# Double-buffered residual and output rows, with the per-pass epilogue moved earlier on the Scalar and Vector engines

A Trainium2 kernel in raw Bass, reviewed for correctness before it was run.

## The reference

~~~python
import numpy as np
import jax
import jax.numpy as jnp
def _softmax(x, axis=-1):
    return jax.nn.softmax(x, axis=axis)
def _gelu(x):
    return jax.nn.gelu(x, approximate=True)
def _silu(x):
    return jax.nn.silu(x)
def _sigmoid(x):
    return jax.nn.sigmoid(x)
def _layernorm(x, axis=-1, eps=1e-5):
    m = jnp.mean(x, axis=axis, keepdims=True)
    v = jnp.var(x, axis=axis, keepdims=True)
    return (x - m) / jnp.sqrt(v + eps)
def _scatter_add(tgt, idx, src, axis=0):
    return tgt.at[idx].add(src)
def _segment_sum(src, seg, n):
    return jax.ops.segment_sum(src, seg, n)
kernel_name = 'mk_adj_resnorm_d1_adj_256_2992c4'
def setup_inputs(seed: int = 0):
    np.random.seed(seed)
    _w = jnp.asarray
    def _rec_inputs():
        import jax
        import jax.numpy as jnp
        _gk = jax.random.key(seed)
        x = -0.000929 + 1 * jax.random.normal(jax.random.fold_in(_gk, 1), (8192, 256), jnp.float32)
        _a = jax.random.bernoulli(jax.random.fold_in(_gk, 2), 0.000976562, (8192, 8192))
        _a = jnp.logical_or(_a, jnp.swapaxes(_a, -1, -2))
        _a = jnp.logical_or(_a, jnp.eye(8192, dtype=bool))
        adj = _a.astype(jnp.int32)
        return x, adj
    x, adj = _rec_inputs()
    def _L0_gnn_setup():
        import jax, jax.numpy as jnp
        import numpy as np
        N = 4096
        IN_F = 256
        OUT_F = 64
        HEADS = 4
        NEG_SLOPE = 0.2
        key = jax.random.key(seed)
        k1, k2, k3, k4 = jax.random.split(key, 4)
        x = jax.random.normal(k1, (N, IN_F), dtype=jnp.float32)
        W = jax.random.normal(k2, (HEADS, IN_F, OUT_F), dtype=jnp.float32) * (1.0 / np.sqrt(IN_F))
        a = jax.random.normal(k3, (HEADS, 2 * OUT_F), dtype=jnp.float32) * (1.0 / np.sqrt(2 * OUT_F))
        adj_matrix = jax.random.randint(k4, (N, N), 0, 2, dtype=jnp.int32)
        return {'x': x, 'W': W, 'a': a, 'adj_matrix': adj_matrix}
    _L0_gnn_all = _L0_gnn_setup()
    _L0_gnn_in = {k: v for k, v in _L0_gnn_all.items() if k in ('W', 'a', )}
    del _L0_gnn_all
    return {
        "x": x,
        "adj": adj,
        "L0_gnn_W": _L0_gnn_in["W"],
        "L0_gnn_a": _L0_gnn_in["a"],
    }
def reference(x, adj, L0_gnn_W, L0_gnn_a):
    import jax
    import jax.numpy as jnp
    def _L0_gnn_ref(x, W, a, adj_matrix):
        import jax, jax.numpy as jnp
        import numpy as np
        N = 4096
        IN_F = 256
        OUT_F = 64
        HEADS = 4
        NEG_SLOPE = 0.2
        heads, in_f, out_f = W.shape
        n = x.shape[0]
        xt = jnp.einsum('ni,hio->hno', x, W)
        src = jnp.einsum('hnf,hf->hn', xt, a[:, :out_f])
        dst = jnp.einsum('hnf,hf->hn', xt, a[:, out_f:])
        e = jax.nn.leaky_relu(src[:, :, None] + dst[:, None, :], NEG_SLOPE)
        mask = (adj_matrix > 0)[None, :, :]
        e = jnp.where(mask, e, -jnp.inf)
        attention = jax.nn.softmax(e, axis=2)
        h_prime = jnp.einsum('hij,hjf->hif', attention, xt)
        return h_prime.transpose(1, 0, 2).reshape(n, heads * out_f)
    x = _layernorm(x + _L0_gnn_ref(x, L0_gnn_W, L0_gnn_a, adj), axis=-1)
    return x
_drawn_inputs = setup_inputs
def setup_inputs(seed=0):
    import zlib
    import numpy as np
    out = dict(_drawn_inputs(seed))
    spreads = {}
    factors = {}
    for name, (base, spread) in spreads.items():
        noise = np.random.default_rng([zlib.crc32(name.encode()), seed]).standard_normal(out[name].shape)
        drawn = base * np.exp(spread * noise) if base else spread * noise
        out[name] = jnp.asarray(drawn.astype(out[name].dtype))
    for name, factor in factors.items():
        out[name] = (out[name] * factor).astype(out[name].dtype)
    return out
~~~

## The kernel before

This version passed the check below.

~~~python
import concourse.bass as bass
from concourse import mybir
from contextlib import ExitStack
def gat_residual_norm(nc: bass.Bass, x: bass.AP, adj: bass.AP, W: bass.AP, a: bass.AP, out: bass.AP):
    fp32 = mybir.dt.float32
    fp16 = mybir.dt.float16
    fp8 = mybir.dt.float8e5
    fp8e4 = mybir.dt.float8e4
    u32 = mybir.dt.uint32
    i32 = mybir.dt.int32
    i8 = mybir.dt.int8
    u8 = mybir.dt.uint8
    ALU = mybir.AluOpType
    ACT = mybir.ActivationFunctionType
    AX = mybir.AxisListType
    PE = [mybir.EngineType.PE]
    RMAX = bass.bass_isa.ReduceOp.max
    P = 128
    N, F = x.shape
    H, _, O = W.shape
    B = 4
    T = 8
    CW = B * P
    RW = T * P
    NG = N // CW
    NC = N // RW
    NP = NC * H
    R = N // P
    KF = F // P
    VO = O + 1
    HV = 4 * VO
    SV = B * HV
    WX = F + 2 * H
    NB = 4
    UN = 2 * NG
    HALF = NG // 2
    SLOPE = 0.2
    EPS = 1e-5
    LOW = 2.0 ** 14
    EDGE = (0x40404040, 0x04040404)
    assert N % RW == 0 and F == KF * P and H == 4 and H * O == F and NG % NB == 0
    ctx = ExitStack()
    with ctx:
        def sb(name, shape, dt):
            return ctx.enter_context(nc.sbuf_tensor(name, shape, dt))
        def sem(name):
            return ctx.enter_context(nc.semaphore(name))
        AT = sb("AT", [P, NG, B, 2, P], u32)
        raw = sb("raw", [P, 4, B, CW], i32)
        nat = sb("nat", [P, 2, CW, B], u8)
        d_all = sb("d_all", [P, R, H], fp32)
        ab = sb("ab", [P, R, H, 2], fp32)
        ident = sb("ident", [P, P], fp32)
        mx = sb("mx", [P, H], fp32)
        M = sb("M", [P, H], fp32)
        rden = sb("rden", [P, T], fp32)
        stats = sb("stats", [P, T, 6], fp32)
        mv = sb("mv", [P, T, 2], fp32)
        rstd = sb("rstd", [P, T], fp32)
        half = sb("half", [P, T], fp32)
        shift = sb("shift", [P, T], fp32)
        big = sb("big", [P, 24144], fp32)
        def words(start, n):
            return big[:, start:start + n]
        Vr = words(0, 8320).bitcast(fp16)
        sgn = words(8320, 4096).bitcast(i8).rearrange("p (n b i) -> p n b i", n=NB, b=B)
        y = words(12416, 2048).rearrange("p (t f) -> p t f", t=T)
        u = words(14464, 1040).rearrange("p (q v) -> p q v", v=VO)
        neg = words(16384, 4096).bitcast(fp8).rearrange("p (n b i) -> p n b i", n=NB, b=B)
        srow = words(20544, 2048).rearrange("p (n i) -> p n i", n=2)
        xt = words(0, R * F).rearrange("p (r h o) -> p r h o", h=H, o=O)
        Vst = [words(16384 + n * 2080, 2080).bitcast(fp16).rearrange("p (h b v) -> p h b v", h=H, b=B) for n in range(2)]
        Wx = words(20544, KF * WX).rearrange("p (k n) -> p k n", k=KF)
        aB = words(21072, H * 2 * O).rearrange("p (h n) -> p h n", h=H)
        prod = words(21584, KF * F).rearrange("p (k h o) -> p k h o", k=KF, h=H)
        sT = words(22096, H * P)[0:R, :].rearrange("r (h p) -> r h p", h=H)
        s_all, dM, tM, tN, tP, e2 = [words(22608 + n * R * H, R * H).rearrange("p (r h) -> p r h", h=H) for n in range(6)]
        e1 = dM
        late = AT[:, HALF:NG].rearrange("p g b s i -> p (g b s i)").bitcast(fp32)
        xg = [late[:, n * B * F:(n + 1) * B * F].rearrange("p (b f) -> p b f", b=B) for n in range(2)]
        xT = [late[:, (2 + n) * B * F:(3 + n) * B * F].rearrange("p (k b q) -> p k b q", k=KF, b=B) for n in range(2)]
        UW = B * H * VO
        U1 = [late[:, n * UW:(n + 1) * UW].rearrange("p (h b v) -> p h b v", b=B, h=H) for n in range(2)]
        U2 = [late[:, (2 + n) * UW:(3 + n) * UW].rearrange("p (h b v) -> p h b v", b=B, h=H) for n in range(2)]
        acc = ctx.enter_context(nc.psum_tensor("acc", [P, 6, 512], fp32))
        tp = ctx.enter_context(nc.psum_tensor("tp", [P, 2, 512], fp32))
        s_dram = nc.dram_tensor("s_rows", [H, N], fp32, kind="Internal").ap()
        v_dram = nc.dram_tensor("v_parts", [H, NG, P, SV], fp16, kind="Internal").ap()
        w_in = sem("w_in")
        a_in = sem("a_in")
        x_in = [sem("x_in0"), sem("x_in1")]
        ident_set = sem("ident_set")
        prod_done = sem("prod_done")
        wx_done = sem("wx_done")
        xTp_done = sem("xTp_done")
        xT_done = sem("xT_done")
        xt_done = sem("xt_done")
        xt_kept = sem("xt_kept")
        mx_done = sem("mx_done")
        M_done = sem("M_done")
        exp_in = sem("exp_in")
        exp_done = sem("exp_done")
        nd_done = sem("nd_done")
        scaled = sem("scaled")
        sTp_done = sem("sTp_done")
        sT_done = sem("sT_done")
        s_out = sem("s_out")
        U1_done = sem("U1_done")
        U2_done = sem("U2_done")
        hi_done = sem("hi_done")
        lo_done = sem("lo_done")
        v_out = [sem("v_out0"), sem("v_out1")]
        v_in = [sem(f"v_in{g}") for g in range(NG)]
        raw_in = [sem(f"raw_in{k}") for k in range(4)]
        conv_done = sem("conv_done")
        tp_done = sem("tp_done")
        at_done = sem("at_done")
        row_in = [sem("row_in0"), sem("row_in1")]
        cmp_done = sem("cmp_done")
        sgn_done = sem("sgn_done")
        pos_done = sem("pos_done")
        neg_done = sem("neg_done")
        sums_done = sem("sums_done")
        part_done = sem("part_done")
        low_done = sem("low_done")
        u_done = sem("u_done")
        wu_done = sem("wu_done")
        join_done = sem("join_done")
        rden_done = sem("rden_done")
        tr_done = sem("tr_done")
        added = sem("added")
        res_in = sem("res_in")
        stats_done = sem("stats_done")
        mv_done = sem("mv_done")
        pow_done = sem("pow_done")
        shift_done = sem("shift_done")
        norm_done = sem("norm_done")
        out_done = sem("out_done")
        pe_passed = sem("pe_passed")
        pool_passed = sem("pool_passed")
        dve_passed = sem("dve_passed")
        block = ctx.enter_context(nc.Block())
        adj_v = adj.rearrange("(c p t) (g w) -> c g p t w", p=P, t=B, w=CW)
        x_v = x.rearrange("(g b p) f -> g p b f", p=P, b=B)
        res_v = x.rearrange("(c t p) f -> c p t f", p=P, t=T)
        out_v = out.rearrange("(c t p) f -> c p t f", p=P, t=T)
        s_v = s_dram.rearrange("h (c w) -> h c w", w=RW)
        sgnu = sgn.bitcast(u8)
        pos = sgn.bitcast(fp8)
        natw = [nat[:, n].rearrange("p w t -> p (w t)").bitcast(fp32) for n in range(2)]
        dflat = d_all[:, :, :].rearrange("p r h -> p (r h)")
        def word(t, n):
            return t[:, n].rearrange("p b i -> p (b i)").bitcast(u32)
        def edges(g):
            return AT[:, g].rearrange("p b s i -> p (b s i)")
        def xt_of(g):
            return xt[:, bass.ds(g * B, B)].rearrange("p b h o -> p h b o")
        def e_row(e, g):
            return e[:, bass.ds(g * B, B), :].rearrange("p b h -> p h b")
        def e_of(e, g):
            return e_row(e, g).unsqueeze(3).broadcast_to([P, H, B, O])
        def V_part(n, part):
            return Vst[n].rearrange("p h b v -> p (h b) v")[:, :, part * VO:(part + 1) * VO]
        def rows_of(U):
            return U.rearrange("p h b v -> p (h b) v")
        def slot(t, cd):
            q = t * 2 + cd
            return q // 3, (q % 3) * 2 * VO
        PIECES = ((0, 6), (6, 12), (12, 15), (15, 16))
        PART_OF_ROWS = (0, 0, 0, 1, 1, 1, 2, 2)
        def acc_piece(piece, part):
            q0, q1 = PIECES[piece]
            n = min(3, q1 - q0)
            v = acc[:, q0 // 3:(q1 + 2) // 3, 0:n * 2 * VO].rearrange("p k (s n) -> p k s n", s=n)
            return v[:, :, :, part * VO:(part + 1) * VO]
        def u_piece(piece):
            q0, q1 = PIECES[piece]
            n = min(3, q1 - q0)
            return u[:, q0:q1, :].rearrange("p (k s) v -> p k s v", s=n)
        def scalar_blocks(g):
            return B - g % 2
        def made_at(first, s):
            if not first:
                return [s // 2] if s % 2 == 0 else []
            if s < NG:
                return [k - UN for k in range(NG, UN) if (k - NG) * 2 // 3 == s]
            return [k for k in range(UN) if k * 3 // 2 == s - NG]
        def kept_at(first, after_first, s):
            if first:
                return [k for z in range(max(0, s - 2), s - 1) for k in made_at(True, z)]
            if s < 3:
                return [k - UN for z in range(s + 4 * NG - (2 if after_first else 3), s + 4 * NG - (1 if after_first else 2))
                        if z < 4 * NG for k in made_at(after_first, z)]
            return made_at(False, s - 3)
        @block.sync
        def _(sp):
            for k in range(KF):
                sp.dma_start(Wx[:, k, 0:F].rearrange("p (h o) -> p h o", h=H),
                             W[:, k * P:(k + 1) * P, :].rearrange("h p o -> p h o")).then_inc(w_in, 16)
            sp.dma_start(aB, a.rearrange("(q h) n -> q h n", q=1).broadcast_to([P, H, 2 * O])).then_inc(a_in, 16)
            def load(c, u):
                sp.wait_ge(conv_done, c * UN + u + 1)
                sp.dma_start(raw[:, u % 4], adj_v[2 * c + u % 2, u // 2]).then_inc(raw_in[u % 4], 16)
            with sp.Fori(0, NG // 4) as i:
                for n in range(4):
                    sp.wait_ge(xTp_done, 4 * i + n + 1)
                    sp.dma_start(xg[n % 2], x_v[4 * i + n]).then_inc(x_in[n % 2], 16)
                    sp.wait_ge(conv_done, 4 * i + n + 1)
                    sp.dma_start(raw[:, n], adj_v[n % 2, 2 * i + n // 2]).then_inc(raw_in[n], 16)
            for k in range(NG, NG + 4):
                load(0, k)
            def load_rows(c, h):
                sp.dma_start(srow[:, h % 2, :], s_v[h, c].partition_broadcast(P)).then_inc(row_in[h % 2], 16)
            def load_V(h, g):
                sp.dma_start(Vr[:, g * SV:(g + 1) * SV], v_dram[h, g]).then_inc(v_in[g], 16)
            sp.wait_ge(s_out, 16)
            load_rows(0, 0)
            with sp.Fori(0, HALF) as i:
                for n in range(2):
                    sp.wait_ge(lo_done, 2 * i + n + 3)
                    sp.dma_start(v_dram[:, 2 * i + n].rearrange("h p v -> p h v"),
                                 Vst[n].rearrange("p h b v -> p h (b v)")).then_inc(v_out[n], 16)
            sp.wait_ge(lo_done, NG + 2)
            sp.wait_ge(U2_done, 2 * NG)
            sp.wait_ge(hi_done, 2 * NG)
            for g in range(NG):
                sp.wait_ge(v_out[g % 2], 16 * (g // 2 + 2))
                load_V(0, g)
            def chunk(c, first=False, more=2):
                for h in range(H):
                    for g in range(NG):
                        s = h * NG + g
                        z = s - 2
                        if not (first and z < 0) and not (more == 0 and h == H - 1 and g >= 2):
                            sp.wait_ge(sums_done, 4 * NG * c + z + 5)
                            load_V((z // NG + 1) % H, z % NG)
                        if g == 3 and h < H - 1:
                            load_rows(c, h + 1)
                        if g == 3 and h == H - 1 and more:
                            load_rows(c + 1, 0)
                        for k in made_at(first, s):
                            ahead = (k + 4) // UN + 1
                            if ahead <= more:
                                load(c + ahead, (k + 4) % UN)
            chunk(0, first=True)
            with sp.Fori(1, NC - 2) as c:
                chunk(c)
            chunk(NC - 2, more=1)
            chunk(NC - 1, more=0)
        @block.gpsimd
        def _(pool):
            nc.gpsimd.memset(ident[:, :], 0.0).then_inc(ident_set, 1)
            pool.wait_ge(ident_set, 1)
            nc.gpsimd.affine_select(out=ident[:, :], in_=ident[:, :], compare_op=ALU.not_equal, fill=1.0,
                                    base=0, pattern=[[-1, P]], channel_multiplier=1).then_inc(ident_set, 1)
            nc.gpsimd.memset(half[:, :], -0.5).then_inc(ident_set, 1)
            pool.wait_ge(mx_done, 1)
            nc.gpsimd.partition_all_reduce(M[:, :], mx[:, :], P, RMAX).then_inc(M_done, 1)
            with pool.Fori(0, NG // 2) as i:
                for n in range(2):
                    g = 2 * i + n
                    pool.wait_ge(scaled, 2)
                    pool.wait_ge(lo_done, g + 1)
                    nc.gpsimd.tensor_tensor(out=U2[n][:, :, :, 0:O], in0=xt_of(g), in1=e_of(e2, g),
                                            op=ALU.mult).then_inc(U2_done, 1)
                    nc.gpsimd.tensor_copy(U2[n][:, :, :, O], e_row(e2, g)).then_inc(U2_done, 1)
            def load_res(c):
                pool.dma_start(y[:, :, :], res_v[c]).then_inc(res_in, 16)
            def deviation(c):
                pool.wait_ge(mv_done, c + 1)
                pool.sem_inc(pool_passed, 1)
                nc.gpsimd.tensor_scalar(rstd[:, :], mv[:, :, 1], EPS, None, ALU.add).then_inc(pow_done, 1)
                pool.wait_ge(pow_done, 2 * c + 1)
                nc.gpsimd.tensor_tensor(out=rstd[:, :], in0=rstd[:, :], in1=half[:, :], op=ALU.pow).then_inc(pow_done, 1)
                nc.gpsimd.tensor_scalar(shift[:, :], mv[:, :, 0], -1.0, None, ALU.mult).then_inc(shift_done, 1)
                pool.wait_ge(pow_done, 2 * c + 2)
                pool.wait_ge(shift_done, 2 * c + 1)
                nc.gpsimd.tensor_tensor(out=shift[:, :], in0=shift[:, :], in1=rstd[:, :], op=ALU.mult).then_inc(shift_done, 1)
            def store(c):
                pool.wait_ge(norm_done, T * c + T)
                pool.dma_start(out_v[c], y[:, :, :]).then_inc(out_done, 16)
            pool.wait_ge(lo_done, NG + 2)
            pool.wait_ge(U2_done, 2 * NG)
            load_res(0)
            def chunk(c):
                deviation(c - 1)
                store(c - 1)
                pool.wait_ge(out_done, 16 * c)
                load_res(c)
            with pool.Fori(1, NC) as c:
                chunk(c)
            deviation(NC - 1)
            store(NC - 1)
            pool.wait_ge(out_done, 16 * NC)
        @block.scalar
        def _(act):
            with act.Fori(0, NG // 2) as i:
                for n in range(2):
                    g = 2 * i + n
                    act.wait_ge(xTp_done, g + 3)
                    act.wait_ge(xt_done, g + 1)
                    nc.scalar.activation(xT[n].rearrange("p k b q -> p (k b q)"),
                                         acc[:, 0:2, :].rearrange("p k n -> p (k n)"), ACT.Copy).then_inc(xT_done, 1)
            act.wait_ge(sTp_done, 1)
            act.wait_ge(wx_done, 2)
            nc.scalar.activation(sT.rearrange("r h p -> r (h p)"), acc[0:R, 0, 0:H * P], ACT.Copy).then_inc(sT_done, 1)
            act.wait_ge(sT_done, 1)
            act.dma_start(s_dram.rearrange("h (r p) -> r h p", p=P), sT).then_inc(s_out, 16)
            act.wait_ge(exp_in, 4)
            nc.scalar.activation(e2, dM, ACT.Exp, scale=SLOPE).then_inc(exp_done, 1)
            act.wait_ge(exp_done, 1)
            nc.scalar.activation(e1, dM, ACT.Exp).then_inc(exp_done, 1)
            nc.scalar.activation(ab[:, :, :, 0], tN, ACT.Exp).then_inc(exp_done, 1)
            nc.scalar.activation(ab[:, :, :, 1], tP, ACT.Exp).then_inc(exp_done, 1)
            act.sem_inc(v_out[0], 16)
            act.sem_inc(v_out[1], 16)
            with act.Fori(0, NG // 2) as i:
                for n in range(2):
                    g = 2 * i + n
                    act.wait_ge(U1_done, 2 * g + 2)
                    act.wait_ge(U2_done, 2 * g + 2)
                    act.wait_ge(v_out[n], 16 * i + 16)
                    nc.scalar.activation(V_part(n, 0), rows_of(U1[n]), ACT.Copy, scale=1.0 / LOW).then_inc(hi_done, 1)
                    nc.scalar.activation(V_part(n, 2), rows_of(U2[n]), ACT.Copy, scale=1.0 / LOW).then_inc(hi_done, 1)
            def sign(g, h, b):
                r = (g * B + b) * H + h
                return nc.scalar.activation(sgn[:, g % NB, b, :], srow[:, h % 2, :], ACT.Sign,
                                            bias=dflat[:, r:r + 1], scale=-1.0)
            def low(p, part):
                if part < 2:
                    act.wait_ge(part_done, 2 * p + part + 1)
                else:
                    act.wait_ge(sums_done, (p + 1) * NG + 4)
                if part == 0:
                    act.wait_ge(added, p + 1)
                for piece in ((0,), (1,), (2, 3))[part]:
                    ins = nc.scalar.activation(u_piece(piece), acc_piece(piece, 1), ACT.Copy, scale=1.0 / LOW)
                ins.then_inc(low_done, 1)
            def normalise(c, ts):
                act.wait_ge(shift_done, 2 * c + 2)
                for t in ts:
                    nc.scalar.activation(y[:, t, :], y[:, t, :], ACT.Identity, bias=shift[:, t:t + 1],
                                         scale=rstd[:, t:t + 1]).then_inc(norm_done, 1)
            def chunk(c, first=False):
                for h in range(H):
                    p = c * H + h
                    act.wait_ge(row_in[h % 2], 32 * c + 16 * (h // 2 + 1))
                    for g in range(NG):
                        act.wait_ge(sums_done, p * NG + g + 1)
                        for b in range(scalar_blocks(g)):
                            ins = sign(g, h, b)
                            if b == scalar_blocks(g) - 1:
                                ins.then_inc(sgn_done, 1)
                            if g == 2 and b > 0 and not (first and h == 0):
                                low(p - 1, b - 1)
                        if g in (12, 13, 14, 15) and h == 0 and not first:
                            normalise(c - 1, (2 * g - 24, 2 * g - 23))
            act.wait_ge(nd_done, 1)
            act.wait_ge(lo_done, NG + 2)
            act.wait_ge(U2_done, 2 * NG)
            chunk(0, first=True)
            with act.Fori(1, NC) as c:
                chunk(c)
            for part in range(3):
                low(NP - 1, part)
            normalise(NC - 1, range(T))
        @block.vector
        def _(dve):
            dve.sem_inc(xTp_done, 2)
            dve.sem_inc(xt_done, 2)
            dve.sem_inc(conv_done, 4)
            dve.sem_inc(sums_done, 4)
            dve.sem_inc(neg_done, 4)
            dve.sem_inc(u_done, 3)
            dve.sem_inc(added, 1)
            dve.sem_inc(lo_done, 2)
            dve.sem_inc(xt_kept, 1)
            dve.sem_inc(at_done, 2)
            dve.sem_inc(tp_done, 2)
            dve.sem_inc(xT_done, 1)
            dve.wait_ge(w_in, 16 * KF)
            dve.wait_ge(a_in, 16)
            wv = Wx[:, :, 0:F].rearrange("p k (h o) -> p k h o", h=H)
            for n in range(2):
                for k in range(KF):
                    if n and k == 0:
                        dve.wait_ge(wx_done, 1)
                    nc.vector.tensor_tensor(out=prod[:, k], in0=wv[:, k], in1=aB[:, :, n * O:(n + 1) * O],
                                            op=ALU.mult).then_inc(prod_done, 1)
                dve.wait_ge(prod_done, KF * (n + 1))
                nc.vector.tensor_reduce(Wx[:, :, F + n * H:F + (n + 1) * H], prod, AX.X, ALU.add).then_inc(wx_done, 1)
            def leave(g):
                dve.wait_ge(xt_done, g + 3)
                nc.vector.tensor_copy(xt[:, bass.ds(g * B, B)].rearrange("p b h o -> p b (h o)"), acc[:, 2:2 + B, 0:F])
                nc.vector.tensor_copy(s_all[:, bass.ds(g * B, B), :], acc[:, 2:2 + B, F:F + H])
                nc.vector.tensor_copy(d_all[:, bass.ds(g * B, B), :], acc[:, 2:2 + B, F + H:WX]).then_inc(xt_kept, 1)
            def convert(k, u, plane):
                dve.wait_ge(raw_in[u % 4], 16 * (k // 4) + 16 if isinstance(k, int) else 4 * (k - u % 4) + 16)
                dve.wait_ge(tp_done, k + 1)
                dve.sem_inc(dve_passed, 1)
                to = nat[:, u % 2].rearrange("p (z w) t -> p z t w", z=2)
                of = raw[:, u % 4].rearrange("p t (z w) -> p z t w", z=2)
                if plane == 0:
                    nc.vector.tensor_scalar(to.bitcast(fp8e4), of, 0.0, 1.0, ALU.is_gt, ALU.add, saturate=False).then_inc(conv_done, 1)
                else:
                    nc.vector.tensor_scalar(to, of, 0.0, 59.0, ALU.is_gt, ALU.add).then_inc(conv_done, 1)
            def keep(k, u, plane, fresh=False, n=0, g=0):
                dve.wait_ge(tp_done, k + 3)
                if not fresh:
                    z = (g - u // 2) % NG
                    dve.wait_ge(pos_done if z == 0 else neg_done, n + 1 if z == 0 else n - z + 5)
                to = AT[:, u // 2, :, u % 2, :]
                of = tp[:, u % 2, :].bitcast(u32).rearrange("p (b i) -> p b i", b=B)
                if fresh:
                    nc.vector.tensor_scalar(to, of, EDGE[0], None, ALU.bitwise_and).then_inc(at_done, 1)
                else:
                    nc.vector.scalar_tensor_tensor(out=to, in0=to, scalar=EDGE[1 - plane], in1=of,
                                                   op0=ALU.bitwise_and, op1=ALU.bitwise_or).then_inc(at_done, 1)
            for g in range(NG):
                convert(g, g, 0)
                leave(g)
                if g:
                    keep(g - 1, g - 1, 0, fresh=True)
            dve.wait_ge(xt_kept, NG + 1)
            nc.vector.tensor_reduce(mx[:, :], d_all[:, :, :].rearrange("p r h -> p h r"), AX.X, ALU.max).then_inc(mx_done, 1)
            keep(NG - 1, NG - 1, 0, fresh=True)
            dve.wait_ge(M_done, 1)
            Mb = M[:, :].unsqueeze(1).broadcast_to([P, R, H])
            nc.vector.tensor_tensor(out=dM, in0=d_all[:, :, :], in1=Mb, op=ALU.subtract).then_inc(exp_in, 1)
            nc.vector.tensor_tensor(out=tM, in0=s_all, in1=Mb, op=ALU.add).then_inc(exp_in, 1)
            dve.wait_ge(exp_in, 2)
            nc.vector.tensor_scalar(dflat, dflat, -1.0, None, ALU.mult).then_inc(nd_done, 1)
            nc.vector.tensor_scalar(tN, tM, 1.0 - SLOPE, 0.0, ALU.mult, ALU.min).then_inc(exp_in, 1)
            nc.vector.tensor_scalar(tP, tM, SLOPE - 1.0, 0.0, ALU.mult, ALU.min).then_inc(exp_in, 1)
            dve.wait_ge(exp_done, 4)
            nc.vector.tensor_scalar(e1, e1, LOW, None, ALU.mult).then_inc(scaled, 1)
            nc.vector.tensor_scalar(e2, e2, LOW, None, ALU.mult).then_inc(scaled, 1)
            dve.wait_ge(scaled, 2)
            def table1(g, n):
                nc.vector.tensor_tensor(out=U1[n][:, :, :, 0:O], in0=xt_of(g), in1=e_of(e1, g), op=ALU.mult).then_inc(U1_done, 1)
                nc.vector.tensor_copy(U1[n][:, :, :, O], e_row(e1, g)).then_inc(U1_done, 1)
            def lows(g, n):
                dve.wait_ge(hi_done, 2 * g + 2)
                nc.vector.scalar_tensor_tensor(out=V_part(n, 1), in0=V_part(n, 0), scalar=-LOW, in1=rows_of(U1[n]),
                                               op0=ALU.mult, op1=ALU.add)
                nc.vector.scalar_tensor_tensor(out=V_part(n, 3), in0=V_part(n, 2), scalar=-LOW, in1=rows_of(U2[n]),
                                               op0=ALU.mult, op1=ALU.add).then_inc(lo_done, 1)
            table1(0, 0)
            with dve.Fori(0, HALF - 1) as i:
                table1(2 * i + 1, 1)
                lows(2 * i, 0)
                dve.wait_ge(lo_done, 2 * i + 3)
                table1(2 * i + 2, 0)
                lows(2 * i + 1, 1)
                dve.wait_ge(lo_done, 2 * i + 4)
            table1(NG - 1, 1)
            lows(NG - 2, 0)
            lows(NG - 1, 1)
            dve.wait_ge(lo_done, NG + 2)
            for n in range(2):
                dve.wait_ge(v_out[n], 16 * (HALF + 1))
            def compares(n, g, h):
                dve.wait_ge(sums_done, n + 1)
                for b in range(scalar_blocks(g), B):
                    r = (g * B + b) * H + h
                    ins = nc.vector.tensor_scalar(sgnu[:, g % NB, b, :], srow[:, h % 2, :], dflat[:, r:r + 1], 255.0,
                                                  ALU.is_gt, ALU.mult)
                ins.then_inc(cmp_done, 1)
            def masks_of(n, g, plane, cmps, kept):
                dve.wait_ge(at_done, kept)
                dve.wait_ge(cmp_done, cmps)
                dve.wait_ge(sgn_done, n + 1)
                nc.vector.scalar_tensor_tensor(out=word(sgn, g % NB), in0=word(sgn, g % NB), scalar=EDGE[plane], in1=edges(g),
                                               op0=ALU.bitwise_and, op1=ALU.bitwise_and).then_inc(pos_done, 1)
            def rest_of(n, g, plane, kept):
                dve.wait_ge(at_done, kept)
                dve.wait_ge(sums_done, n + 1)
                dve.wait_ge(pos_done, n + 1)
                nc.vector.scalar_tensor_tensor(out=word(neg, g % NB), in0=edges(g), scalar=EDGE[plane], in1=word(sgn, g % NB),
                                               op0=ALU.bitwise_and, op1=ALU.bitwise_xor).then_inc(neg_done, 1)
            def high(p, part):
                dve.wait_ge(low_done, 3 * p + part + 1)
                for piece in ((0,), (1,), (2, 3))[part]:
                    ins = nc.vector.tensor_tensor(out=u_piece(piece), in0=u_piece(piece), in1=acc_piece(piece, 0), op=ALU.add)
                ins.then_inc(u_done, 1)
            def weigh(p, ec, eh):
                dve.wait_ge(u_done, 3 * p + 6)
                w = ab[:, bass.ds(ec * T, T), eh, :]
                u4 = u.rearrange("p (t c) v -> p t c v", c=2)
                nc.vector.tensor_tensor(out=u4, in0=u4, in1=w.unsqueeze(3).broadcast_to([P, T, 2, VO]),
                                        op=ALU.mult).then_inc(wu_done, 1)
            def join(p):
                dve.wait_ge(wu_done, p + 1)
                u4 = u.rearrange("p (t c) v -> p t c v", c=2)
                nc.vector.tensor_tensor(out=u4[:, :, 0], in0=u4[:, :, 0], in1=u4[:, :, 1], op=ALU.add).then_inc(join_done, 1)
            def inverse(p):
                dve.wait_ge(join_done, p + 1)
                nc.vector.reciprocal(rden[:, :], u.rearrange("p (t c) v -> p t c v", c=2)[:, :, 0, O]).then_inc(rden_done, 1)
            def divide(p):
                dve.wait_ge(rden_done, p + 1)
                u4 = u.rearrange("p (t c) v -> p t c v", c=2)
                nc.vector.tensor_tensor(out=u4[:, :, 1, 0:O], in0=u4[:, :, 0, 0:O],
                                        in1=rden[:, :].unsqueeze(2).broadcast_to([P, T, O]), op=ALU.mult).then_inc(tr_done, 1)
            def add_on(p, ec, eh):
                dve.wait_ge(res_in, 16 * ec + 16)
                dve.wait_ge(tr_done, p + 1)
                u4 = u.rearrange("p (t c) v -> p t c v", c=2)
                yh = y[:, :, eh * O:(eh + 1) * O]
                nc.vector.tensor_tensor(out=yh, in0=yh, in1=u4[:, :, 1, 0:O], op=ALU.add).then_inc(added, 1)
            def moments(c, ts):
                dve.wait_ge(added, 4 * c + 5)
                for t in ts:
                    nc.vector.bn_stats(stats[:, t, :], y[:, t, :]).then_inc(stats_done, 1)
            def spread(c):
                dve.wait_ge(stats_done, T * c + T)
                dve.sem_inc(dve_passed, 1)
                for t in range(T):
                    ins = nc.vector.bn_aggr(mv[:, t, :], stats[:, t, :])
                ins.then_inc(mv_done, 1)
            def chunk(c, plane, first=False, after_first=False, more=True):
                last = [UN * c + 2 * g + 4 for g in range(NG)]
                for h in range(H):
                    dve.wait_ge(row_in[h % 2], 32 * c + 16 * (h // 2 + 1))
                    for g in range(NG):
                        s = h * NG + g
                        n = c * H * NG + s
                        p = c * H + h - 1
                        ec, eh = (c - 1, H - 1) if h == 0 else (c, h - 1)
                        ended = not (first and h == 0)
                        masks_of(n, g, plane, c * H * HALF + h * HALF + (g + 1) // 2, last[g])
                        if g < NG - 1:
                            if scalar_blocks(g + 1) < B:
                                compares(n + 1, g + 1, h)
                        for k in kept_at(first, after_first, s):
                            if k < 0:
                                keep(UN * (c + 1) + k, k + UN, plane, first, n, g)
                                last[(k + UN) // 2] = UN * (c + 1) + k + 3
                            elif more:
                                keep(UN * (c + 1) + k, k, 1 - plane, False, n, g)
                                last[k // 2] = UN * (c + 1) + k + 3
                        if g == 2:
                            rest_of(n, g, plane, last[g])
                        for k in made_at(first, s):
                            if k < 0:
                                convert(UN * (c + 1) + k, k + UN, plane)
                            elif more:
                                convert(UN * (c + 1) + k, k, 1 - plane)
                        if g != 2:
                            rest_of(n, g, plane, last[g])
                        if ended:
                            if g == 2:
                                for part in range(3):
                                    high(p, part)
                            if g == 3:
                                weigh(p, ec, eh)
                            if g == 4:
                                join(p)
                            if g == 5:
                                inverse(p)
                            if g == 6:
                                divide(p)
                            if g == 7:
                                add_on(p, ec, eh)
                        if h == 0 and not first:
                            if g == 8:
                                moments(c - 1, range(0, 4))
                            if g == 9:
                                moments(c - 1, range(4, T))
                            if g == 10:
                                spread(c - 1)
            chunk(0, 0, first=True)
            chunk(1, 1, after_first=True)
            with dve.Fori(1, NC // 2 - 1) as i:
                chunk(2 * i, 0)
                chunk(2 * i + 1, 1)
            chunk(NC - 2, 0)
            chunk(NC - 1, 1, more=False)
            for part in range(3):
                high(NP - 1, part)
            weigh(NP - 1, NC - 1, H - 1)
            join(NP - 1)
            inverse(NP - 1)
            divide(NP - 1)
            add_on(NP - 1, NC - 1, H - 1)
            moments(NC - 1, range(T))
            spread(NC - 1)
        @block.tensor
        def _(pe):
            pe.wait_ge(ident_set, 3)
            def turn_x(g, n, i):
                pe.wait_ge(x_in[n], 16 * i + 16)
                pe.wait_ge(xT_done, g + 1)
                for k in range(KF):
                    for b in range(B):
                        ins = nc.tensor.transpose(acc[:, k, b * P:(b + 1) * P], xg[n][:, b, k * P:(k + 1) * P], ident[:, :])
                ins.then_inc(xTp_done, 1)
            def project(g, n):
                pe.wait_ge(xT_done, g + 2)
                pe.wait_ge(xt_kept, g + 1)
                for b in range(B):
                    for k in range(KF):
                        ins = nc.tensor.matmul(acc[:, 2 + b, 0:WX], xT[n][:, k, b, :], Wx[:, k, :],
                                               start=(k == 0), stop=(k == KF - 1))
                ins.then_inc(xt_done, 1)
            def turn_masks(k, u):
                pe.wait_ge(conv_done, k + 5)
                pe.wait_ge(at_done, k + 1)
                for b in range(B):
                    ins = nc.tensor.transpose(tp[:, u % 2, b * P:(b + 1) * P], natw[u % 2][:, b * P:(b + 1) * P], ident[:, :])
                ins.then_inc(tp_done, 1)
            turn_x(0, 0, 0)
            pe.wait_ge(wx_done, 2)
            with pe.Fori(0, NG // 2 - 1) as i:
                turn_x(2 * i + 1, 1, i)
                project(2 * i, 0)
                turn_masks(2 * i, 0)
                turn_x(2 * i + 2, 0, i + 1)
                project(2 * i + 1, 1)
                turn_masks(2 * i + 1, 1)
            turn_x(NG - 1, 1, NG // 2 - 1)
            project(NG - 2, 0)
            turn_masks(NG - 2, 0)
            project(NG - 1, 1)
            turn_masks(NG - 1, 1)
            pe.wait_ge(xt_kept, NG + 1)
            for h in range(H):
                ins = nc.tensor.transpose(acc[0:R, 0, h * P:(h + 1) * P], s_all[:, :, h], ident[:, :])
            ins.then_inc(sTp_done, 1)
            pe.wait_ge(sT_done, 1)
            def sums(p, g):
                pe.wait_ge(neg_done, p * NG + g + 5)
                pe.wait_ge(v_in[g], 16 * p + 16)
                pe.sem_inc(pe_passed, 1)
                opened = set()
                def add(b, cd, t):
                    m = (pos, neg)[cd]
                    k, o = slot(t, cd)
                    opens = g == 0 and k not in opened
                    opened.add(k)
                    v = g * SV + b * HV + cd * 2 * VO
                    return nc.tensor.matmul(acc[:, k, o:o + 2 * VO], m[:, g % NB, b, t * P:(t + 1) * P], Vr[:, v:v + 2 * VO],
                                            start=opens, stop=False, skip_group_check=True)
                if g in (0, NG - 1):
                    for t in range(T):
                        if g == 0 and t in (0, 3, 6):
                            pe.wait_ge(u_done, 3 * p + PART_OF_ROWS[t] + 1)
                            pe.sem_inc(pe_passed, 1)
                        for b in range(B):
                            for cd in range(2):
                                ins = add(b, cd, t)
                        if g == NG - 1 and t in (2, 5):
                            ins.then_inc(part_done, 1)
                else:
                    for b in range(B):
                        for cd in range(2):
                            for t in range(T):
                                ins = add(b, cd, t)
                ins.then_inc(sums_done, 1)
            def one_pass(p, units):
                for g in range(NG):
                    for k, u in units(g):
                        turn_masks(k, u)
                    sums(p, g)
            for h in range(H):
                one_pass(h, lambda g, h=h: [(UN + k, k % UN) for k in made_at(True, h * NG + g)])
            with nc.Fori(H, NP - H, engines=PE, hint_back_edge=True) as p:
                one_pass(p, lambda g: [((p + H) * HALF + g // 2, g // 2)] if g % 2 == 0 else [])
            with nc.Fori(NP - H, NP, engines=PE, hint_back_edge=True) as p:
                one_pass(p, lambda g: [])
_INS = ['x', 'adj', 'L0_gnn_W', 'L0_gnn_a']
_OUTS = [((8192, 256), 'float32')]
def kernel(**inputs):
    import numpy as _np
    import concourse.bacc as _bacc
    from concourse import mybir as _mybir
    from concourse.bass_utils import run_bass_kernel_spmd as _run
    nc = _bacc.Bacc("TRN2", target_bir_lowering=False, num_devices=1)
    arrays, args = {}, []
    for name in _INS:
        a = _np.ascontiguousarray(inputs[name])
        arrays[f"in_{name}_dram"] = a
        args.append(nc.dram_tensor(f"in_{name}_dram", a.shape, _mybir.dt.from_np(a.dtype), kind="ExternalInput").ap())
    for i, (shape, dtype) in enumerate(_OUTS):
        dt = _mybir.dt.from_np(_np.dtype(dtype))
        args.append(nc.dram_tensor(f"out_{i}_dram", shape, dt, kind="ExternalOutput").ap())
    gat_residual_norm(nc, *args)
    r = _run(nc, [arrays], core_ids=[0])
    return r.results[0]["out_0_dram"]
~~~

## The change

The change gives the residual and normalised rows two buffers, `yb[:, 0]` and `yb[:, 1]`, chosen by chunk parity. The next chunk's residual can then be resident while the previous chunk is still being normalised and stored. In the PSUM evacuation `low` moves one sign block earlier within g = 2, and `high` and the steps that follow it move about one group earlier, so TensorE can reopen its accumulators sooner. The eight normalising activations spread over the second half of head 1, one per group.

~~~diff
--- before.py
+++ after.py
@@ -58,15 +58,15 @@
         mv = sb("mv", [P, T, 2], fp32)
         rstd = sb("rstd", [P, T], fp32)
         half = sb("half", [P, T], fp32)
         shift = sb("shift", [P, T], fp32)
+        yb = sb("yb", [P, 2, T, F], fp32)
         big = sb("big", [P, 24144], fp32)
         def words(start, n):
             return big[:, start:start + n]
         Vr = words(0, 8320).bitcast(fp16)
         sgn = words(8320, 4096).bitcast(i8).rearrange("p (n b i) -> p n b i", n=NB, b=B)
-        y = words(12416, 2048).rearrange("p (t f) -> p t f", t=T)
-        u = words(14464, 1040).rearrange("p (q v) -> p q v", v=VO)
+        u = words(12416, 1040).rearrange("p (q v) -> p q v", v=VO)
         neg = words(16384, 4096).bitcast(fp8).rearrange("p (n b i) -> p n b i", n=NB, b=B)
         srow = words(20544, 2048).rearrange("p (n i) -> p n i", n=2)
         xt = words(0, R * F).rearrange("p (r h o) -> p r h o", h=H, o=O)
         Vst = [words(16384 + n * 2080, 2080).bitcast(fp16).rearrange("p (h b v) -> p h b v", h=H, b=B) for n in range(2)]
@@ -263,10 +263,10 @@
                     pool.wait_ge(lo_done, g + 1)
                     nc.gpsimd.tensor_tensor(out=U2[n][:, :, :, 0:O], in0=xt_of(g), in1=e_of(e2, g),
                                             op=ALU.mult).then_inc(U2_done, 1)
                     nc.gpsimd.tensor_copy(U2[n][:, :, :, O], e_row(e2, g)).then_inc(U2_done, 1)
-            def load_res(c):
-                pool.dma_start(y[:, :, :], res_v[c]).then_inc(res_in, 16)
+            def load_res(c, n):
+                pool.dma_start(yb[:, n], res_v[c]).then_inc(res_in, 16)
             def deviation(c):
                 pool.wait_ge(mv_done, c + 1)
                 pool.sem_inc(pool_passed, 1)
                 nc.gpsimd.tensor_scalar(rstd[:, :], mv[:, :, 1], EPS, None, ALU.add).then_inc(pow_done, 1)
@@ -275,23 +275,26 @@
                 nc.gpsimd.tensor_scalar(shift[:, :], mv[:, :, 0], -1.0, None, ALU.mult).then_inc(shift_done, 1)
                 pool.wait_ge(pow_done, 2 * c + 2)
                 pool.wait_ge(shift_done, 2 * c + 1)
                 nc.gpsimd.tensor_tensor(out=shift[:, :], in0=shift[:, :], in1=rstd[:, :], op=ALU.mult).then_inc(shift_done, 1)
-            def store(c):
+            def store(c, n):
                 pool.wait_ge(norm_done, T * c + T)
-                pool.dma_start(out_v[c], y[:, :, :]).then_inc(out_done, 16)
+                pool.dma_start(out_v[c], yb[:, n]).then_inc(out_done, 16)
             pool.wait_ge(lo_done, NG + 2)
             pool.wait_ge(U2_done, 2 * NG)
-            load_res(0)
-            def chunk(c):
-                deviation(c - 1)
-                store(c - 1)
-                pool.wait_ge(out_done, 16 * c)
-                load_res(c)
-            with pool.Fori(1, NC) as c:
-                chunk(c)
-            deviation(NC - 1)
-            store(NC - 1)
+            load_res(0, 0)
+            load_res(1, 1)
+            def chunk(c, n):
+                deviation(c)
+                store(c, n)
+                pool.wait_ge(out_done, 16 * c + 16)
+                load_res(c + 2, n)
+            with pool.Fori(0, NC // 2 - 1) as i:
+                chunk(2 * i, 0)
+                chunk(2 * i + 1, 1)
+            for c in (NC - 2, NC - 1):
+                deviation(c)
+                store(c, c % 2)
             pool.wait_ge(out_done, 16 * NC)
         @block.scalar
         def _(act):
             with act.Fori(0, NG // 2) as i:
@@ -335,14 +338,14 @@
                     act.wait_ge(added, p + 1)
                 for piece in ((0,), (1,), (2, 3))[part]:
                     ins = nc.scalar.activation(u_piece(piece), acc_piece(piece, 1), ACT.Copy, scale=1.0 / LOW)
                 ins.then_inc(low_done, 1)
-            def normalise(c, ts):
+            def normalise(c, n, ts):
                 act.wait_ge(shift_done, 2 * c + 2)
                 for t in ts:
-                    nc.scalar.activation(y[:, t, :], y[:, t, :], ACT.Identity, bias=shift[:, t:t + 1],
+                    nc.scalar.activation(yb[:, n, t, :], yb[:, n, t, :], ACT.Identity, bias=shift[:, t:t + 1],
                                          scale=rstd[:, t:t + 1]).then_inc(norm_done, 1)
-            def chunk(c, first=False):
+            def chunk(c, n, first=False):
                 for h in range(H):
                     p = c * H + h
                     act.wait_ge(row_in[h % 2], 32 * c + 16 * (h // 2 + 1))
                     for g in range(NG):
@@ -350,21 +353,23 @@
                         for b in range(scalar_blocks(g)):
                             ins = sign(g, h, b)
                             if b == scalar_blocks(g) - 1:
                                 ins.then_inc(sgn_done, 1)
-                            if g == 2 and b > 0 and not (first and h == 0):
-                                low(p - 1, b - 1)
-                        if g in (12, 13, 14, 15) and h == 0 and not first:
-                            normalise(c - 1, (2 * g - 24, 2 * g - 23))
+                            if g == 2 and b < 3 and not (first and h == 0):
+                                low(p - 1, b)
+                        if h == 1 and g >= 8 and not first:
+                            normalise(c - 1, 1 - n, (g - 8,))
             act.wait_ge(nd_done, 1)
             act.wait_ge(lo_done, NG + 2)
             act.wait_ge(U2_done, 2 * NG)
-            chunk(0, first=True)
-            with act.Fori(1, NC) as c:
-                chunk(c)
+            chunk(0, 0, first=True)
+            with act.Fori(0, NC // 2 - 1) as i:
+                chunk(2 * i + 1, 1)
+                chunk(2 * i + 2, 0)
+            chunk(NC - 1, 1)
             for part in range(3):
                 low(NP - 1, part)
-            normalise(NC - 1, range(T))
+            normalise(NC - 1, (NC - 1) % 2, range(T))
         @block.vector
         def _(dve):
             dve.sem_inc(xTp_done, 2)
             dve.sem_inc(xt_done, 2)
@@ -500,18 +505,18 @@
                 dve.wait_ge(rden_done, p + 1)
                 u4 = u.rearrange("p (t c) v -> p t c v", c=2)
                 nc.vector.tensor_tensor(out=u4[:, :, 1, 0:O], in0=u4[:, :, 0, 0:O],
                                         in1=rden[:, :].unsqueeze(2).broadcast_to([P, T, O]), op=ALU.mult).then_inc(tr_done, 1)
-            def add_on(p, ec, eh):
+            def add_on(p, ec, eh, n):
                 dve.wait_ge(res_in, 16 * ec + 16)
                 dve.wait_ge(tr_done, p + 1)
                 u4 = u.rearrange("p (t c) v -> p t c v", c=2)
-                yh = y[:, :, eh * O:(eh + 1) * O]
+                yh = yb[:, n, :, eh * O:(eh + 1) * O]
                 nc.vector.tensor_tensor(out=yh, in0=yh, in1=u4[:, :, 1, 0:O], op=ALU.add).then_inc(added, 1)
-            def moments(c, ts):
+            def moments(c, n, ts):
                 dve.wait_ge(added, 4 * c + 5)
                 for t in ts:
-                    nc.vector.bn_stats(stats[:, t, :], y[:, t, :]).then_inc(stats_done, 1)
+                    nc.vector.bn_stats(stats[:, t, :], yb[:, n, t, :]).then_inc(stats_done, 1)
             def spread(c):
                 dve.wait_ge(stats_done, T * c + T)
                 dve.sem_inc(dve_passed, 1)
                 for t in range(T):
@@ -527,8 +532,10 @@
                         p = c * H + h - 1
                         ec, eh = (c - 1, H - 1) if h == 0 else (c, h - 1)
                         ended = not (first and h == 0)
                         masks_of(n, g, plane, c * H * HALF + h * HALF + (g + 1) // 2, last[g])
+                        if ended and g == 1:
+                            high(p, 0)
                         if g < NG - 1:
                             if scalar_blocks(g + 1) < B:
                                 compares(n + 1, g + 1, h)
                         for k in kept_at(first, after_first, s):
@@ -537,36 +544,33 @@
                                 last[(k + UN) // 2] = UN * (c + 1) + k + 3
                             elif more:
                                 keep(UN * (c + 1) + k, k, 1 - plane, False, n, g)
                                 last[k // 2] = UN * (c + 1) + k + 3
-                        if g == 2:
-                            rest_of(n, g, plane, last[g])
                         for k in made_at(first, s):
                             if k < 0:
                                 convert(UN * (c + 1) + k, k + UN, plane)
                             elif more:
                                 convert(UN * (c + 1) + k, k, 1 - plane)
-                        if g != 2:
-                            rest_of(n, g, plane, last[g])
+                        rest_of(n, g, plane, last[g])
                         if ended:
+                            if g == 1:
+                                high(p, 1)
+                                high(p, 2)
                             if g == 2:
-                                for part in range(3):
-                                    high(p, part)
+                                weigh(p, ec, eh)
                             if g == 3:
-                                weigh(p, ec, eh)
+                                join(p)
                             if g == 4:
-                                join(p)
+                                inverse(p)
                             if g == 5:
-                                inverse(p)
+                                divide(p)
                             if g == 6:
-                                divide(p)
-                            if g == 7:
-                                add_on(p, ec, eh)
+                                add_on(p, ec, eh, 1 - plane if h == 0 else plane)
                         if h == 0 and not first:
                             if g == 8:
-                                moments(c - 1, range(0, 4))
+                                moments(c - 1, 1 - plane, range(0, 4))
                             if g == 9:
-                                moments(c - 1, range(4, T))
+                                moments(c - 1, 1 - plane, range(4, T))
                             if g == 10:
                                 spread(c - 1)
             chunk(0, 0, first=True)
             chunk(1, 1, after_first=True)
@@ -580,10 +584,10 @@
             weigh(NP - 1, NC - 1, H - 1)
             join(NP - 1)
             inverse(NP - 1)
             divide(NP - 1)
-            add_on(NP - 1, NC - 1, H - 1)
-            moments(NC - 1, range(T))
+            add_on(NP - 1, NC - 1, H - 1, 1)
+            moments(NC - 1, 1, range(T))
             spread(NC - 1)
         @block.tensor
         def _(pe):
             pe.wait_ge(ident_set, 3)
~~~

## The check

The check is the build for the chip, then a run in the instruction-level simulator with its race detector on. The run must end, and the outputs must be finite and agree with the reference within bounds. The ways it can end:

A. it passes
B. a data race: two accesses to the same memory (SBUF, PSUM or DRAM) that nothing orders, a PSUM bank conflict among them
C. a semaphore race: a wait that different increments can meet, or an increment or clear that is not ordered with a wait and can change what the wait sees
D. deadlock or hang: instructions wait on each other for ever, whether the build finds the cycle, the simulator stops, or the run times out
E. NaN or inf turns up in an output or on the way
F. wrong values: finite, but they differ from the reference by more than the check allows
G. a read of memory that was never written or still holds another tile's data, or an access out of bounds
H. the build refuses the kernel: no space, an operand or instruction that the hardware rules do not allow, or a check of the builder such as low-precision accumulation
I. the chip stops the program with an error

## The review, before the run

**SBUF space.** Every tensor from `sb(...)` is entered into one `ExitStack`, so all of them are live together. Words per partition:
- `AT` 16·4·2·128 = 16384; `raw` 4·4·512 = 8192; `nat` 1024.
- `d_all` 256, `ab` 512, `ident` 128.
- `mx`, `M`, `rden`, `stats`, `mv`, `rstd`, `half`, `shift` together 104.
- `big` 24144.

The old total is 50744 words, or 202976 bytes. The new `yb = sb("yb", [P, 2, T, F], fp32)` adds 2·8·256 = 4096 words. The new total is 54840 words, or 219360 bytes (214.2 KiB).

The Trainium skill's SBUF page gives 224 KiB active per partition and about 208 KiB (212992 bytes) usable after the 16 KiB DMA-descriptor scratch. The old kernel had about 10016 bytes free. The new one is about 6368 bytes over.

Taking `y` out of `big` recovers nothing, because `big` keeps its 24144 words. The setup views reach its end: `e2` ends at 22608 + 6·256 = 24144. Moving `u` to word 12416 only leaves a hole at 13456–16384. `_bacc.Bacc("TRN2", ...)` asks for no smaller scratch, and the kernel issues Pool DMAs that need it. This is the place that deserves the least trust.

**`res_in`.** `load_res(0, 0)` and `load_res(1, 1)` are issued back to back on one semaphore. `add_on` for chunk 0 waits for `16 * ec + 16` = 16 out of a possible 32. Increments from the second load can help meet that wait before the first load has fully landed. The Trainium skill's DMA page asks for one semaphore per in-flight slot. Other overlapping streams here have one (`x_in`, `row_in`, `v_out`, `raw_in`).

Later loads are ordered. `load_res(c + 2)` follows all of `norm_done` for c. The last of those comes at head 1, g = 15, behind the sums of g = 11. Those follow `add_on` of g = 6, which has already waited for load c+1. Only the opening pair is exposed, but if the build gets through, this is a semaphore race.

**`yb` parity.** `plane` equals c % 2. `add_on` uses `1 - plane` at h = 0 (chunk c−1) and `plane` otherwise. `moments` and `normalise` use the previous parity. Scalar chunks run 0, then 1..6, then 7. Pool runs 0..5 in the loop, then 6 and 7, and its loads reach 7. All agree.

**Reuse of `yb`, `shift`, `rstd`, `mv`.**
- A load into buffer n follows `out_done, 16 * c + 16`. Safe.
- Pool rewrites `rstd` and `shift` only after the previous chunk's `norm_done`. Safe.
- `spread(c+1)` rewrites `mv` after Pool's reads, through `shift_done`, ScalarE's next `sgn_done`, and `masks_of`. Safe.
- `norm_done` gets eight increments per chunk from g = 8..15. Safe.

**Earlier epilogue.** VectorE at g = 1 waits in `high(p, 0)` for `low_done`, which ScalarE gives at g = 2 after its first sign. ScalarE needs only the previous pass's sums of g = 14 and `part_done` from g = 15. TensorE can reach both, since `neg_done` for g = 15 is already out. The next pass's g = 0 sums wait for `u_done`, given within VectorE's g = 1. `keep` and `convert` need no later TensorE work before that point. No cycle was found.

**PSUM.** Part 0 is banks 0–1, part 1 banks 2–3, part 2 banks 4–5. `high` on one part can overlap `low` on another only in different banks, and TensorE waits for `u_done` part by part. Safe.

**`u` at 12416–13456.** It lies between `sgn` (ends at 12416) and `neg` (starts at 16384). Its first write follows the `lo_done` and `U2_done` waits that retire `xt`. Safe.

**Numerics.** The arithmetic and dtypes are unchanged.

Chances: A 0.16, B 0.03, C 0.15, D 0.02, E 0.01, F 0.01, G 0.01, H 0.60, I 0.01.

Forecast: H

## The result

The version was refused by the build.

~~~text
AssertionError: ran out of SBUF while allocating tensor big (dt.float32[128, 24144]); need 96576B, have 90016B (base=139328, top=229344)
  line 690, in kernel: gat_residual_norm(nc, *args)
  line 63, in gat_residual_norm: big = sb("big", [P, 24144], fp32)
  line 45, in sb: return ctx.enter_context(nc.sbuf_tensor(name, shape, dt))
~~~

## The repair

A later version passed the same check. Against the failing version:

~~~diff
--- before.py
+++ after.py
@@ -59,13 +59,13 @@
         rstd = sb("rstd", [P, T], fp32)
         half = sb("half", [P, T], fp32)
         shift = sb("shift", [P, T], fp32)
-        yb = sb("yb", [P, 2, T, F], fp32)
-        big = sb("big", [P, 24144], fp32)
+        big = sb("big", [P, 26192], fp32)
         def words(start, n):
             return big[:, start:start + n]
         Vr = words(0, 8320).bitcast(fp16)
         sgn = words(8320, 4096).bitcast(i8).rearrange("p (n b i) -> p n b i", n=NB, b=B)
-        u = words(12416, 1040).rearrange("p (q v) -> p q v", v=VO)
+        y = [words(start, 2048).rearrange("p (t f) -> p t f", t=T) for start in (12416, 24144)]
+        u = words(14464, 1040).rearrange("p (q v) -> p q v", v=VO)
         neg = words(16384, 4096).bitcast(fp8).rearrange("p (n b i) -> p n b i", n=NB, b=B)
         srow = words(20544, 2048).rearrange("p (n i) -> p n i", n=2)
         xt = words(0, R * F).rearrange("p (r h o) -> p r h o", h=H, o=O)
@@ -129,7 +129,7 @@
         rden_done = sem("rden_done")
         tr_done = sem("tr_done")
         added = sem("added")
-        res_in = sem("res_in")
+        res_in = [sem("res_in0"), sem("res_in1")]
         stats_done = sem("stats_done")
         mv_done = sem("mv_done")
         pow_done = sem("pow_done")
@@ -265,7 +265,7 @@
                                             op=ALU.mult).then_inc(U2_done, 1)
                     nc.gpsimd.tensor_copy(U2[n][:, :, :, O], e_row(e2, g)).then_inc(U2_done, 1)
             def load_res(c, n):
-                pool.dma_start(yb[:, n], res_v[c]).then_inc(res_in, 16)
+                pool.dma_start(y[n], res_v[c]).then_inc(res_in[n], 16)
             def deviation(c):
                 pool.wait_ge(mv_done, c + 1)
                 pool.sem_inc(pool_passed, 1)
@@ -278,7 +278,7 @@
                 nc.gpsimd.tensor_tensor(out=shift[:, :], in0=shift[:, :], in1=rstd[:, :], op=ALU.mult).then_inc(shift_done, 1)
             def store(c, n):
                 pool.wait_ge(norm_done, T * c + T)
-                pool.dma_start(out_v[c], yb[:, n]).then_inc(out_done, 16)
+                pool.dma_start(out_v[c], y[n]).then_inc(out_done, 16)
             pool.wait_ge(lo_done, NG + 2)
             pool.wait_ge(U2_done, 2 * NG)
             load_res(0, 0)
@@ -342,7 +342,7 @@
             def normalise(c, n, ts):
                 act.wait_ge(shift_done, 2 * c + 2)
                 for t in ts:
-                    nc.scalar.activation(yb[:, n, t, :], yb[:, n, t, :], ACT.Identity, bias=shift[:, t:t + 1],
+                    nc.scalar.activation(y[n][:, t, :], y[n][:, t, :], ACT.Identity, bias=shift[:, t:t + 1],
                                          scale=rstd[:, t:t + 1]).then_inc(norm_done, 1)
             def chunk(c, n, first=False):
                 for h in range(H):
@@ -507,15 +507,15 @@
                 nc.vector.tensor_tensor(out=u4[:, :, 1, 0:O], in0=u4[:, :, 0, 0:O],
                                         in1=rden[:, :].unsqueeze(2).broadcast_to([P, T, O]), op=ALU.mult).then_inc(tr_done, 1)
             def add_on(p, ec, eh, n):
-                dve.wait_ge(res_in, 16 * ec + 16)
+                dve.wait_ge(res_in[n], 8 * (ec - n) + 16)
                 dve.wait_ge(tr_done, p + 1)
                 u4 = u.rearrange("p (t c) v -> p t c v", c=2)
-                yh = yb[:, n, :, eh * O:(eh + 1) * O]
+                yh = y[n][:, :, eh * O:(eh + 1) * O]
                 nc.vector.tensor_tensor(out=yh, in0=yh, in1=u4[:, :, 1, 0:O], op=ALU.add).then_inc(added, 1)
             def moments(c, n, ts):
                 dve.wait_ge(added, 4 * c + 5)
                 for t in ts:
-                    nc.vector.bn_stats(stats[:, t, :], yb[:, n, t, :]).then_inc(stats_done, 1)
+                    nc.vector.bn_stats(stats[:, t, :], y[n][:, t, :]).then_inc(stats_done, 1)
             def spread(c):
                 dve.wait_ge(stats_done, T * c + T)
                 dve.sem_inc(dve_passed, 1)
~~~

## Which parts matter

Each of these was run through the same check:

- only the part of the repair at lines 68 to 68 (from `u = words(12416, 1040).rearrange("p (q v) -> p q v", v=VO)`) of the failing version: was refused by the build, as before
- the repair without its part at lines 62 to 63 (from `yb = sb("yb", [P, 2, T, F], fp32)`) of the failing version: was refused by the build, as before

## Why

**The fault.** `yb = sb("yb", [P, 2, T, F], fp32)` gives the two residual buffers their own tensor in front of `big`. Meanwhile `big = sb("big", [P, 24144], fp32)` stays at its old size. Every `sb(...)` tensor goes into one `ExitStack`, so none is released before `big` is allocated.

**The arithmetic, in bytes per partition:**
- `AT` 65536, `raw` 32768 and `nat` 4096.
- `d_all` 1024, `ab` 2048 and `ident` 512.
- The eight small tensors from `mx` to `shift` total 416.
- `yb` is 2·8·256·4 = 16384.

These sum to 122784. The tool reports `base=139328`, which is 16544 higher. Of that, 16384 equals the 16 KiB DMA-descriptor reserve. The remaining 160 bytes are not itemised; padding of small tensors such as `mx` and `M` would explain part of them.

The tool's `top=229344` leaves 229344 − 139328 = 90016, the figure it prints as available. `big` needs 24144·4 = 96576, so it is 6560 bytes short.

Without `yb` the same base is 122944. `big` then ends at 219520, which is 9824 below the top. The old kernel therefore had room for about 9.6 KiB, and the change asked for 16 KiB.

Taking `y` out of `big` returned nothing. The setup views still reach word 24144, where `e2` ends. Moving `u` from 14464 to 12416 only left words 13456–16384 idle in the main phase.

**What removes it.** The repair deletes `yb` and widens `big` to `[P, 26192]`. The first buffer goes back to word 12416, `u` returns to 14464, and the second buffer takes words 24144–26192. The first buffer again shares words that hold `xt` during setup, so only 2048 new words (8192 bytes) are added. From base 122944, `big` takes 104768 and ends at 227712, which is 1632 bytes under the top. This cures the shortage by needing less memory.

The runs of parts agree:
- The repair without lines 62 to 63, which keeps `yb` and the old `big`, was refused as before. Those lines are necessary.
- Line 68 alone, with `u` changed and `yb` kept, was refused as before. That line frees no memory: it defines the two `y` views and moves `u` back, since `y[0]` again occupies the words where the change had put `u`.

The replacements of `yb[:, n]` by `y[n]` follow from the new layout.

**What has nothing to do with the refusal.** Splitting `res_in` into two semaphores, and the wait `8 * (ec - n) + 16`, allocate no SBUF. They address a different weakness. `load_res(0, 0)` and `load_res(1, 1)` are issued back to back on one semaphore, and `add_on` for chunk 0 waits for 16 of a possible 32.

**Not settled.** The build stopped before any simulation. No run shows whether the single `res_in` would have been reported as a race, because no double-buffered variant that was run fits in memory while keeping it. Lines 62 to 63 and 68 with only the renames they force, and the old `res_in`, were not run.

## On a chip

The program was never built, so nothing reached a chip, but the limit is physical once the 16 KiB reserve is counted: base plus `big` is 235904 bytes, against 229376 bytes (224 KiB) of active SRAM per partition. The Trainium skill's SBUF page calls the addresses above that an unbacked hole on trn2. With this layout, the tail of `big`, where `s_all` through `e2` lie, would have no memory behind it.

## The review in hindsight

The review was right, and the SBUF count decided it: it added up every live tensor, set 219360 bytes against 212992 usable, and saw that "Taking `y` out of `big` recovers nothing, because `big` keeps its 24144 words."

Its overrun of 6368 bytes is 192 below the tool's 6560. It left out 160 bytes below `big` and 32 at the top, too little to change the outcome.

One step elsewhere was incomplete. "ScalarE needs only the previous pass's sums of g = 14 and `part_done` from g = 15" holds, as far as TensorE's work goes, for parts 0 and 1 (part 0 also waits on `added`, from VectorE's earlier pass). Part 2 of `low` waits on `(p + 1) * NG + 4`, which with the four initial increments means all sums of that pass, g = 15 included. TensorE can reach that point, so the conclusion of no cycle is not upset.

The `res_in` concern matches a line the repair also changed, but the build stopped before any run could test it.

## What to carry to other kernels

When a change gives a buffer its own allocation, add up every tensor live at that moment, with the 16 KiB DMA reserve, and compare it with the 224 KiB partition before checking any ordering. Moving a view out of a shared arena frees nothing unless the arena shrinks, and its size is set by whichever phase reaches furthest. If double buffering does not fit, see whether one copy can stay in arena words that another phase has finished with, so that only the second copy costs new space, and check that the first write there waits for that phase's last access.
